# A change to a kernel

A Trainium2 kernel in raw Bass. Each change is traced through the code before it is run; then its result is given, and at the end why.

## The inputs

From the reference program:

~~~python
kernel_name = 'mk_decoder_postln_d1_seqx_r8_675d49'
~~~

The reference program's inputs, by name, type and shape:

~~~text
x: float32 [4, 256, 256]
itok_BxS_13_99985: int32 [4, 256]
ctx_2048: float32 [4, 256, 256]
L0_attn_q_proj: float32 [256, 256]
L0_attn_k_proj: float32 [256, 256]
L0_attn_v_proj: float32 [256, 256]
L0_attn_o_proj: float32 [256, 256]
L0_ffn_Wr: float32 [256, 4]
L0_ffn_br: float32 [4]
L0_ffn_Wg: float32 [4, 256, 1024]
L0_ffn_Wu: float32 [4, 256, 1024]
L0_ffn_Wd: float32 [4, 1024, 256]
~~~

## The kernel

This version passes the check below. Parts that the changes do not touch are left out, as marked.

~~~python
from contextlib import ExitStack
import numpy as np
import concourse.bass as bass
import concourse.mybir as mybir
F32, F16, BF16, I32 = mybir.dt.float32, mybir.dt.float16, mybir.dt.bfloat16, mybir.dt.int32
ALU, ACT, AX = mybir.AluOpType, mybir.ActivationFunctionType, mybir.AxisListType
P = 128
B, S, D = 4, 256, 256
H, DK = 16, 16
E, F = 4, 1024
T = B * S
NT = T // P
TB = S // P
# ... lines 14 to 16 left out
NA = NT - TB
NSA = NA + E - 1
DENSE_AT = (3, 6)
assert NSA + TB == NS and len(DENSE_AT) == TB
G = 4
NG = H // G
PAIRS = H // 2
STEPS = B * NG
AHEAD = NG + 1
EARLY = STEPS - AHEAD - 2
SLOT = 64
# ... lines 28 to 30 left out
VW = DK + 1
VROW = H * VW + HEAD - VW + 1
ROW = D + 2
VOCAB_PART = 12500 // E
W_SCALE = 256.0
# ... lines 36 to 39 left out
PARTS = ((0, 6), (6, NS))
# ... lines 41 to 45 left out
CH = 1024
NCTX = E * NK * D // CH
EW = 2 * NK * F + NF * D
NCH = NCTX + E * EW // CH
RING = 4
LATE = 7
WINDOW = 3
WARM_START, WARM_GAP, WARM_END = 30, 8, 5
DOWN = 2 * NK * F
def build(nc, x_tok, xT, ids, wqkvT, woT, ctxT, Wr, br, Wf, out):
    ctx = ExitStack()
    with ctx:
        def sb(name, shape, dt):
            return ctx.enter_context(nc.sbuf_tensor(name, shape, dt))
        def sem(name):
            return ctx.enter_context(nc.semaphore(name))
# ... lines 62 to 67 left out
        X1 = sb("X1", [P, NT, ROW], F32)
# ... lines 69 to 71 left out
        before = sb("before", [P, P], F16)
# ... lines 73 to 111 left out
        mv = sb("mv", [P, 2, 2], F32)
# ... lines 113 to 117 left out
        at = [0]
# ... lines 119 to 139 left out
        QT = [QT0, QT1, wf_hi[:, tail:tail + H * S].rearrange("p (h t) -> p h t", h=H)]
        KT = [KT0, KT1, wf_hi[:, tail + H * S:].rearrange("p (h t) -> p h t", h=PAIRS)]
        Vs = carve([NT, VROW], F32)
        Pf = [carve([3, G * P], F32) for _ in range(2)]
        OS = [carve([S], F32) for _ in range(RINGO)]
# ... lines 145 to 151 left out
        Mn = [carve([TB * H], F16) for _ in range(2)]
        mT = [carve([TB * H], F16) for _ in range(2)]
        at[0] = 0
        XS = carve([NS, ROW], F32)
        a_hi = [carve([NK, P], F16) for _ in range(2)]
        a_lo = [carve([NK, P], F16) for _ in range(2)]
        x2T = carve([NK, P], F32)
        res = [carve([D], F32) for _ in range(2)]
# ... lines 160 to 163 left out
        fin = [carve([D], F32) for _ in range(2)]
        first_hi = [carve([NF, P], F16)]
        first_lo = [carve([NF, P], F16)]
        assert at[0] <= early_end
        at[0] = early_end
# ... lines 169 to 172 left out
        assert at[0] <= batch_end
        at[0] = batch_end
        late = [carve([CH], F32) for _ in range(LATE)]
        assert at[0] <= on_end
# ... lines 177 to 187 left out
        sorted3 = nc.dram_tensor("sorted3", [NR3, ROW], F32, kind="Internal").ap()
        in_ids, in_wo, in_xtok, in_r = (sem(n) for n in ("in_ids", "in_wo", "in_xtok", "in_r"))
        in_wqkv = [sem(f"in_wqkv{k}") for k in range(NK)]
        in_xT = [sem(f"in_xT{b}") for b in range(B)]
        in_ch = [sem(f"in_ch{r}") for r in range(RING)]
        in_late = [sem(f"in_late{r}") for r in range(LATE)]
# ... lines 194 to 200 stand in the diff
            "s_rdy", "maxed", "mT_done", "m_row"))
        st_rdy, exped, av_rdy, o_sb, oS_rdy, o_norm = (sem(n) for n in (
            "st_rdy", "exped", "av_rdy", "o_sb", "oS_rdy", "o_norm"))
        oT_rdy, oT_hi, oT_lo, wo_rdy, res1, bn1, mv1, rs1, x1_rdy = (sem(n) for n in (
            "oT_rdy", "oT_hi", "oT_lo", "wo_rdy", "res1", "bn1", "mv1", "rs1", "x1_rdy"))
        link_v, link_g = sem("link_v"), sem("link_g")
        oh_rdy, cnt_rdy, cnt_sb, pos_rdy, tile_rdy = (sem(n) for n in ("oh_rdy", "cnt_rdy", "cnt_sb", "pos_rdy", "tile_rdy"))
        scat2, scat3 = sem("scat2"), sem("scat3")
        scat_out = [sem(f"scat_out{i}") for i in range(2)]
        ld2 = [sem(f"ld2_{i}") for i in range(NSA)]
        ld3 = [sem(f"ld3_{i}") for i in range(PEEL + 2)]
        a2T, a2hi, a2lo, z_rdy, sg2, h2, h2T, h2hi, h2lo, y2, r2, bn2, mv2, rs2, x2_rdy, x2T_rdy, x2T_sb, lg_rdy = (
            sem(n) for n in ("a2T", "a2hi", "a2lo", "z_rdy", "sg2", "h2", "h2T", "h2hi", "h2lo", "y2", "r2", "bn2", "mv2",
                             "rs2", "x2_rdy", "x2T_rdy", "x2T_sb", "lg_rdy"))
        lg_sb, ex_rdy, w_rdy, row_rdy = (sem(n) for n in ("lg_sb", "ex_rdy", "w_rdy", "row_rdy"))
        oT_last, oT_hi_last, oT_lo_last, id_rdy, pick_rdy, scat3_sent = (sem(n) for n in (
            "oT_last", "oT_hi_last", "oT_lo_last", "id_rdy", "pick_rdy", "scat3_sent"))
        bz, bsg, bh, bhT, bhhi, bhlo = (sem(n) for n in ("bz", "bsg", "bh", "bhT", "bhhi", "bhlo"))
        endT, end_hi, end_lo = sem("endT"), sem("end_hi"), sem("end_lo")
        a3T, a3hi, a3lo, gu_a, gu_b, sg3, h3, h3T, h3hi, h3lo, y3, r3, bn3, mv3, ve3, xrow_rdy, rs3, f3 = (
            sem(n) for n in ("a3T", "a3hi", "a3lo", "gu_a", "gu_b", "sg3", "h3", "h3T", "h3hi", "h3lo", "y3",
# ... lines 222 to 227 left out
        def back_bank(b, qt):
            return (4, 5)[qt] if b == B - 1 else 7
        def project_at(b):
            return 3 if b < B - 1 else 2
# ... lines 232 to 237 left out
        def chunk_dst(c, hi):
            if c < NCTX:
                return (ctx_hi if hi else ctx_lo)[:, c * CH:(c + 1) * CH]
            c -= NCTX
            return (wf_hi if hi else wf_lo)[:, c * CH:(c + 1) * CH]
        def chunk_src(c):
            return ring[:, (c % RING) * CH:(c % RING + 1) * CH]
        xT_st = ring[:, 0:NK * T].rearrange("p (k t) -> p k t", k=NK)
        wqkv_st = ring[:, NK * T:NK * (T + 3 * D)].rearrange("p (k n) -> p k n", k=NK)
# ... lines 247 to 267 stand in the diff
            return i - dense_before(i)
        def dense_of(i):
            return dense_before(i) if i in DENSE_AT else None
        def sorted_of(i):
            return sorted_before(i) if i not in DENSE_AT else None
        def dense_h(j, e):
            return hh[:, e * D:(e + 1) * D]
        def staged(n):
            if n >= NCH - LATE:
                return late[n - (NCH - LATE)], in_late[n - (NCH - LATE)], 16
            r = n % RING
            return ring[:, r * CH:(r + 1) * CH], in_ch[r], 16 * (n // RING + 1)
        block = ctx.enter_context(nc.Block())
        @block.sync
        def _(sp):
            sp.dma_start(ids_sb[:, :], ids).then_inc(in_ids, 16)
            sp.dma_start(xT_st[:, :, 0:S], xT[:, :, 0:S]).then_inc(in_xT[0], 16)
            for k in range(NK):
                sp.dma_start(wqkv_st[:, k], wqkvT[:, k]).then_inc(in_wqkv[k], 16)
            for b in range(1, B):
                sp.dma_start(xT_st[:, :, b * S:(b + 1) * S], xT[:, :, b * S:(b + 1) * S]).then_inc(in_xT[b], 16)
            sp.dma_start(wo_st, woT).then_inc(in_wo, 16)
            sp.dma_start(X1[:, :, 0:D], x_tok).then_inc(in_xtok, 16)
            sp.dma_start(wr_sb[:, :, :], Wr).then_inc(in_r, 16)
            sp.dma_start(br_sb[:, :], br.partition_broadcast(P)).then_inc(in_r, 16)
            sp.wait_ge(fillrow, 1)
            for scratch, rows in ((sorted2, NSA * P), (sorted3, NR3)):
                sp.dma_start(scratch.rearrange("(n p) d -> p n d", p=P),
                             fill[:, :].unsqueeze(1).to_broadcast([P, rows // P, ROW])).then_inc(filled, 16)
            def load(n):
                if n < RING:
                    if n * CH < NK * T:
                        sp.wait_ge(x_lo, B)
                    else:
                        sp.wait_ge(w_lo, NK + 1)
# ... lines 303 to 309 stand in the diff
                dst, arrived, _ = staged(n)
                sp.dma_start(dst, src).then_inc(arrived, 16)
            def max_rows(b):
                sp.wait_ge(mT_done, b + 1)
                if b == 0:
                    sp.wait_ge(const_z, 1)
                    sp.wait_ge(const_q2, 2)
                row = 3 * DK
                rows = QT[b % 3][row:row + 1, :, :].rearrange("o h (t k r) -> o k (h t) r", t=TB, r=32)
                for k in range(4):
                    sp.dma_start(rows[:, k], mT[b % 2][32 * k:32 * (k + 1), :]).then_inc(m_row, 16)
            max_rows(0)
            n = used = 0
            for step in range(STEPS):
                if step % NG == NG - 2 and step + NG + 2 < STEPS:
# ... lines 325 to 334 stand in the diff
                if k is not None:
                    sp.dma_start(XS[:, i, :], sorted2[k * P:(k + 1) * P, :]).then_inc(ld2[k], 16)
            while n < NCH:
                load(n)
                n += 1
            sp.wait_ge(row_rdy, 1)
            for i in range(NS):
                row = sp.value_load(row_i[0:1, i:i + 1], min_val=0, max_val=NR3 - P)
                if i == 0:
                    sp.wait_ge(scat3, 16 * NS)
                sp.dma_start(XS[:, i, :], sorted3[bass.ds(row, P), :]).then_inc(ld3[min(i, PEEL + 1)], 16)
        @block.gpsimd
        def _(pool):
# ... lines 348 to 378 left out
            g.memset(Vs[:, :, 0:H * VW].rearrange("p t (h c) -> p t h c", c=VW)[:, :, :, DK], 1.0)
# ... lines 380 to 383 left out
            g.affine_select(out=maskS[:, :, :], in_=maskS[:, :, :], compare_op=ALU.is_ge, fill=NEG,
                            base=0, pattern=[[0, G], [-1, P]], channel_multiplier=1).then_inc(const_m, 1)
# ... lines 386 to 389 left out
            g.affine_select(out=maskT[:, :, :], in_=maskT[:, :, :], compare_op=ALU.is_ge, fill=NEG,
                            base=0, pattern=[[0, G], [1, P]], channel_multiplier=-1).then_inc(const_m, 1)
            pool.wait_ge(const_m, 2)
            link(g.memset(QT[2][SLOT:P, 0::2, :].bitcast(F32), 0.0))
            g.memset(QT[2][0:SLOT, 1::2, :].bitcast(F32), 0.0).then_inc(const_q2, 1)
            link(g.memset(QT[1][SLOT:P, 0::2, :].bitcast(F32), 0.0))
            g.memset(QT[1][0:SLOT, 1::2, :].bitcast(F32), 0.0).then_inc(const_q2, 1)
# ... lines 397 to 400 left out
            g.memset(X1[:, :, D + 1:D + 2], 0.0)
            link(g.iota(X1[:, :, D], pattern=[[P, NT]], base=0, channel_multiplier=1,
                        allow_small_or_imprecise_dtypes=True))
            def inv_std(var, n, out_sem):
                link(g.tensor_scalar(veps[:, 0:n], var, EPS, None, ALU.add))
                g.tensor_tensor(rstd[:, 0:n], veps[:, 0:n], minus_half[:, 0:n], ALU.pow).then_inc(out_sem, 1)
            def scatter2(b):
                for j in range(TB):
                    tt = TB * b + j
                    pool.wait_ge(x1_rdy, tt + 1)
# ... lines 411 to 427 stand in the diff
                link(g.tensor_scalar(veps[:, j:j + 1], mv[:, j, 1:2], EPS, None, ALU.add))
                g.tensor_tensor(rstd[:, j:j + 1], veps[:, j:j + 1], minus_half[:, 0:1], ALU.pow).then_inc(rs1, 1)
            def inv_std2(i):
                pool.wait_ge(mv2, i + 1)
                link(g.tensor_scalar(veps[:, i % 2:i % 2 + 1], mv[:, i % 2, 1:2], EPS, None, ALU.add))
                g.tensor_tensor(rstd[:, i % 2:i % 2 + 1], veps[:, i % 2:i % 2 + 1], minus_half[:, 0:1],
                                ALU.pow).then_inc(rs2, 1)
            def scatter3(part, i):
                pool.wait_ge(pos_rdy, part + 2)
                pool.wait_ge(w_rdy, part + 1)
                g.indirect_dma_start(sorted3[:, :], bass.IndirectOffsetOnAxis(ap=pos_i[:, i:i + 1], axis=0),
                                     XS[:, i, :], None, bounds_check=NR3 - 1,
# ... lines 440 to 446 left out
            for part, (first, last) in enumerate(PARTS):
                for i in range(max(first, 2), last):
                    scatter3(part, i)
            g.memset(veps[:, :], 0.0).then_inc(scat3_sent, 1)
            def back(i, p):
                pool.wait_ge(mv3, i + 1)
                g.tensor_scalar(veps[:, p:p + 1], mv[:, p, 1:2], EPS, None, ALU.add).then_inc(ve3, 1)
# ... lines 454 to 464 left out
        def _(act):
            a = nc.scalar
            def split_hi(n):
                src, arrived, value = staged(n)
                act.wait_ge(arrived, value)
                if ORDER[n] < NCTX:
                    act.wait_ge(proj_v, NT)
                a.activation(chunk_dst(ORDER[n], True), src, ACT.Copy, scale=W_SCALE).then_inc(c_hi, 1)
            def x_split(b):
                act.wait_ge(in_xT[b], 16)
                a.activation(xTv_hi[:, :, b * S:(b + 1) * S], xT_st[:, :, b * S:(b + 1) * S],
                             ACT.Copy).then_inc(x_hi, 1)
            def proj_hi(tt):
# ... lines 478 to 485 left out
                rep = [P, H, 2, DK]
                a.activation(Ks[j][:, :, 0:3:2, :], qk[:, 1].unsqueeze(2).to_broadcast(rep), ACT.Copy,
                             scale=1 / W_SCALE).then_inc(qkv_hi, 1)
                a.activation(Qs[j][:, :, 0:2, :], qk[:, 0].unsqueeze(2).to_broadcast(rep), ACT.Copy,
                             scale=1 / W_SCALE).then_inc(qkv_hi, 1)
                act.wait_ge(proj_v, tt + 1)
                a.activation(v_heads(tt)[:, :, 0:DK],
                             ps[:, bank_v(tt), 0:D].rearrange("p (h c) -> p h c", h=H), ACT.Copy,
                             scale=1 / W_SCALE).then_inc(qkv_hi, 1)
            def q_odds(tt):
                b, j = divmod(tt, TB)
                act.wait_ge(qT_rdy, tt + 1)
                a.activation(QT[b % 3][SLOT:P, 1::2, j * P:(j + 1) * P],
                             ps16(bank_qT(tt), slice(SLOT, P)).rearrange("p (h t) -> p h t", h=PAIRS),
                             ACT.Copy).then_inc(q_odd, 1)
            x_split(0)
            for k in range(NK):
                act.wait_ge(in_wqkv[k], 16)
                a.activation(wqkv_hi[:, k], wqkv_st[:, k], ACT.Copy, scale=W_SCALE).then_inc(w_hi, 1)
            x_split(1)
            def exps(b, g):
                n = NG * b + g
                act.wait_ge(st_rdy, 2 * n + 1)
                if n >= 2:
                    act.wait_ge(av_rdy, n - 1)
                a.activation(Pf[n % 2][:, 0], ps[:, 3, :], ACT.Exp, scale=DK ** -0.5).then_inc(exped, 1)
                act.wait_ge(st_rdy, 2 * n + 2)
                a.activation(Pf[n % 2][:, 1:3], ps[:, 4:6, :], ACT.Exp, scale=DK ** -0.5).then_inc(exped, 1)
            def o_copy(n):
                act.wait_ge(av_rdy, n + 1)
                if n >= RINGO:
                    act.wait_ge(oS_rdy, TB * ((n - RINGO) // NG + 1))
# ... lines 518 to 534 left out
            act.wait_ge(in_wo, 16)
            a.activation(wo_hi, wo_st, ACT.Copy, scale=W_SCALE).then_inc(w_hi, 1)
            n = 0
            for step in range(STEPS):
                b, g = divmod(step, NG)
                if step >= 2:
                    o_copy(step - 2)
# ... lines 542 to 548 stand in the diff
                    o_hi(b - 1)
                if step == 0:
                    proj_hi(2 * TB)
                    exps(0, 1)
# ... lines 553 to 559 stand in the diff
                    proj_hi(projected_at(step))
            o_copy(STEPS - 2)
            o_copy(STEPS - 1)
            for j in range(TB):
                act.wait_ge(oT_last, j + 1)
                a.activation(OT_hi[:, j], ps[:, LAST_T[j], 0:D].rearrange("p (k t) -> p k t", k=NK),
                             ACT.Copy).then_inc(oT_hi_last, 1)
            a.activation(sg_s[:, 0:1], identF[:, 0:1], ACT.Silu)
            def exps_router(part):
                first, last = PARTS[part]
                act.wait_ge(lg_sb, part + 1)
                a.activation(ex[:, first:last, :], lg[:, first:last, :], ACT.Exp).then_inc(ex_rdy, 1)
            for s in range(NS + 5):
                if s < NS:
                    act.wait_ge(a2T, s + 1)
                    if s >= 2:
                        act.wait_ge(z_rdy, sorted_before(s - 1))
                        if dense_of(s - 2) is not None:
# ... lines 578 to 589 left out
                if k is not None:
# ... lines 591 to 593 left out
                    a.activation(sg_s, ps[:, 1, 0:D], ACT.Silu, scale=1 / W_SCALE).then_inc(sg2, 1)
                if j is not None:
                    split_hi(n)
                    n += 1
                    for half in range(2):
# ... lines 599 to 601 left out
                        a.activation(sg[:, half * 512:(half + 1) * 512], ps[:, (1, 7)[half], :], ACT.Silu,
                                     scale=1 / W_SCALE).then_inc(bsg, 1)
                i = s - 2
                k, j = (sorted_of(i), dense_of(i)) if 0 <= i < NS else (None, None)
                if k is not None:
                    act.wait_ge(h2T, k + 1)
                    if k >= 1:
                        act.wait_ge(y2, max(p for p in range(i) if p not in DENSE_AT) + 1)
                    a.activation(hs_hi, ps[:, 2, 0:D].rearrange("p (k t) -> p k t", k=NK),
                                 ACT.Copy).then_inc(h2hi, 1)
                if j is not None:
# ... lines 613 to 639 left out
            def silu(i, half):
# ... lines 641 to 643 left out
                a.activation(sg[:, half * 512:(half + 1) * 512], ps[:, 2 * half, :], ACT.Silu,
                             scale=1 / W_SCALE).then_inc(sg3, 1)
# ... lines 646 to 651 left out
            def tile(i, p, first=False, last=False, splits=((), ())):
                if not isinstance(i, int):
                    x_row(i + 1)
                silu(i, 0)
                if not first:
                    h_hi3(i - 1)
                if not last:
                    x_hi3(i + 1, 1 - p)
                for c in splits[0]:
                    split_hi(c)
                silu(i, 1)
                for c in splits[1]:
                    split_hi(c)
# ... lines 665 to 668 left out
            for i in range(PEEL):
                splits = ENDING[i + 1] if i + 1 < len(ENDING) else (0, 0)
# ... lines 671 to 684 left out
        def _(dve):
# ... lines 686 to 691 left out
            def split_lo(n):
                dve.wait_ge(c_hi, n + 1)
                v.scalar_tensor_tensor(out=chunk_dst(ORDER[n], False), in0=staged(n)[0], scalar=W_SCALE,
                                       in1=chunk_dst(ORDER[n], True), op0=ALU.mult,
                                       op1=ALU.subtract).then_inc(c_lo, 1)
# ... lines 697 to 714 left out
            def slots():
# ... lines 716 to 723 left out
                v.tensor_copy(pos_i[:, 0:NA], pos[:, 0:NA]).then_inc(pos_rdy, 1)
            def logits(part):
# ... lines 726 to 729 left out
                dve.wait_ge(id_rdy, TB)
# ... lines 731 to 734 left out
                v.tensor_tensor(lg[:, r, :], lg[:, r, :], top[:, r].unsqueeze(2).to_broadcast([P, n, E]),
                                ALU.subtract).then_inc(lg_sb, 1)
            def top_expert(part):
# ... lines 738 to 746 left out
                v.tensor_tensor(oh[:, r, :], ohf[:, r, :], valid[:, r].unsqueeze(2).to_broadcast([P, n, E]),
                                ALU.mult).then_inc(oh_rdy, 1)
            def top_weight(part):
# ... lines 750 to 754 left out
                v.tensor_scalar(XS[:, r, D + 1], top[:, r], 1 / W_SCALE, None, ALU.mult).then_inc(w_rdy, 1)
            def places(part):
                first, last = PARTS[part]
                r, n = slice(first, last), last - first
                dve.wait_ge(cnt_rdy, part + 2)
                dve.wait_ge(scat2, 16 * NA)
# ... lines 761 to 770 left out
                v.tensor_tensor(pos_i[:, r], pos[:, r], off[:, r], ALU.add).then_inc(pos_rdy, 1)
# ... lines 772 to 783 left out
            v.tensor_tensor(oh[:, 0:NA, :].rearrange("p i e -> p e i"), ge[:, 0:E, 0:NA], ge[:, 1:E + 1, 0:NA],
                            ALU.subtract).then_inc(oh_rdy, 1)
            link(v.tensor_tensor(pick[:, :, :], ge[:, 0:E, NA:NT], ge[:, 1:E + 1, NA:NT], ALU.subtract))
            v.tensor_scalar(pick[:, :, :], pick[:, :, :], 1 / W_SCALE, None, ALU.mult).then_inc(pick_rdy, 1)
            def x_low(b):
                dve.wait_ge(x_hi, b + 1)
                t = slice(b * S, (b + 1) * S)
                v.tensor_tensor(xTv_lo[:, :, t], xT_st[:, :, t], xTv_hi[:, :, t], ALU.subtract).then_inc(x_lo, 1)
            x_low(0)
            for k in range(NK):
                dve.wait_ge(w_hi, k + 1)
                v.scalar_tensor_tensor(out=wqkv_lo[:, k], in0=wqkv_st[:, k], scalar=W_SCALE, in1=wqkv_hi[:, k],
                                       op0=ALU.mult, op1=ALU.subtract).then_inc(w_lo, 1)
            counts()
            v.memset(QT[0][SLOT:P, 0::2, :].bitcast(F32), 0.0)
            v.memset(QT[0][0:SLOT, 1::2, :].bitcast(F32), 0.0).then_inc(const_z, 1)
# ... lines 800 to 804 left out
            def proj_lo(tt):
                j = tt % 2
                qk = ps[:, bank_qk(tt), :].rearrange("p (s h c) -> p s h c", s=2, h=H)
                for lo, src, hi in ((
# ... lines 809 to 811 left out
                    v.scalar_tensor_tensor(out=lo, in0=src, scalar=1 / W_SCALE, in1=hi,
                                           op0=ALU.mult, op1=ALU.subtract).then_inc(qkv_lo, 1)
# ... lines 814 to 836 left out
            def max_T(b):
                dve.wait_ge(maxed, 2 * NG * (b + 1))
# ... lines 839 to 841 left out
            def outputs(b, qt):
# ... lines 843 to 847 left out
                v.tensor_tensor(On[:, qt, :].rearrange("p (h c) -> p h c", c=DK), o[:, :, 0:DK],
                                Or[:, qt, :].unsqueeze(2).to_broadcast([P, H, DK]), ALU.mult).then_inc(o_norm, 1)
            def o_lo(b):
# ... lines 851 to 853 left out
                v.tensor_tensor(OT_lo, ps[:, 7, :].rearrange("p (j k t) -> p j k t", j=TB, k=NK), OT_hi,
                                ALU.subtract).then_inc(oT_lo, 1)
            def residual(b):
                for j in range(TB):
# ... lines 858 to 860 left out
                    v.scalar_tensor_tensor(out=X1[:, tt, 0:D], in0=ps[:, 7, j * D:(j + 1) * D], scalar=1 / W_SCALE,
                                           in1=X1[:, tt, 0:D], op0=ALU.mult, op1=ALU.add).then_inc(res1, 1)
            def stats1(b):
                for j in range(TB):
                    tt = TB * b + j
                    dve.wait_ge(res1, tt + 1)
                    v.bn_stats(st[:, j, :], X1[:, tt, 0:D]).then_inc(bn1, 1)
                for j in range(TB):
                    tt = TB * b + j
                    dve.wait_ge(bn1, tt + 1)
                    if b >= 1 and j == 0:
                        dve.wait_ge(rs1, b)
                    v.bn_aggr(mv[:, j, :], st[:, j, :]).then_inc(mv1, 1)
            def norm1(b):
                dve.wait_ge(rs1, b + 1)
                for j in range(TB):
                    tt = TB * b + j
                    dve.wait_ge(mv1, tt + 1)
                    v.tensor_scalar(X1[:, tt, 0:D], X1[:, tt, 0:D], mv[:, j, 0:1], rstd[:, j:j + 1],
                                    ALU.subtract, ALU.mult).then_inc(x1_rdy, 1)
# ... lines 881 to 896 left out
            dve.wait_ge(w_hi, NK + 1)
            v.scalar_tensor_tensor(out=wo_lo, in0=wo_st, scalar=W_SCALE, in1=wo_hi,
                                   op0=ALU.mult, op1=ALU.subtract).then_inc(w_lo, 1)
            proj_lo(2 * TB)
            n = 0
            for step in range(STEPS):
                b, g = divmod(step, NG)
                if b >= 1 and g == 1:
                    outputs(b - 1, 0)
                    if step + AHEAD < STEPS:
                        maxima(*divmod(step + AHEAD, NG), between=lambda: outputs(b - 1, 1))
                    else:
                        outputs(b - 1, 1)
                elif step + AHEAD < STEPS and step != EARLY + 1:
                    maxima(*divmod(step + AHEAD, NG))
                if step == EARLY:
                    maxima(B - 1, NG - 1)
                    max_T(B - 1)
                if g == 2 and b + 1 < B - 1:
                    max_T(b + 1)
                if b >= 1:
                    if g == project_at(b):
                        residual(b - 1)
                        stats1(b - 1)
                    elif g == 0 and b >= 2:
                        norm1(b - 2)
                    elif b == B - 1 and g == 3:
# ... lines 924 to 936 stand in the diff
            outputs(B - 1, 0)
            outputs(B - 1, 1)
            for j in range(TB):
                dve.wait_ge(oT_hi_last, j + 1)
                if j == 0:
                    dve.wait_ge(wo_rdy, TB * (B - 1))
                v.tensor_tensor(OT_lo[:, j], ps[:, LAST_T[j], 0:D].rearrange("p (k t) -> p k t", k=NK), OT_hi[:, j],
                                ALU.subtract).then_inc(oT_lo_last, 1)
            def last_residual(j):
                tt = NT - TB + j
                dve.wait_ge(wo_rdy, tt + 1)
                v.scalar_tensor_tensor(out=X1[:, tt, 0:D], in0=ps[:, LAST_O[j], 0:D], scalar=1 / W_SCALE,
                                       in1=X1[:, tt, 0:D], op0=ALU.mult, op1=ALU.add).then_inc(res1, 1)
                dve.wait_ge(res1, tt + 1)
                v.bn_stats(st[:, j, :], X1[:, tt, 0:D]).then_inc(bn1, 1)
            def last_mean(j):
                tt = NT - TB + j
                dve.wait_ge(bn1, tt + 1)
                v.bn_aggr(mv[:, j, :], st[:, j, :]).then_inc(mv1, 1)
            def last_norm(j):
                dve.wait_ge(rs1, B + j)
                v.tensor_scalar(XS[:, DENSE_AT[j], 0:D], X1[:, NA + j, 0:D], mv[:, j, 0:1], rstd[:, j:j + 1],
                                ALU.subtract, ALU.mult).then_inc(x1_rdy, 1)
# ... lines 960 to 962 left out
            def dense_low(j, half):
                dve.wait_ge(bhhi, 2 * j + half + 1)
                v.tensor_tensor(h_lo[:, 4 * half:4 * half + 4], ps[:, (2, 7)[half], :].rearrange("p (k t) -> p k t", t=P),
                                h_hi[:, 4 * half:4 * half + 4], ALU.subtract).then_inc(bhlo, 1)
            inv = 1 / W_SCALE
            for s in range(NS + 5):
                for part, (_, last) in enumerate(PARTS[:-1]):
# ... lines 970 to 975 left out
                if s < NS:
                    dve.wait_ge(a2hi, s + 1)
                    v.tensor_tensor(a_lo[s % 2], ps[:, 0, 0:D].rearrange("p (k t) -> p k t", k=NK),
                                    a_hi[s % 2], ALU.subtract).then_inc(a2lo, 1)
# ... lines 980 to 983 left out
                if k is not None:
# ... lines 985 to 987 left out
                    v.scalar_tensor_tensor(out=hh_s, in0=ps[:, 1, 0:D], scalar=inv, in1=sg_s,
                                           op0=ALU.mult, op1=ALU.mult).then_inc(h2, 1)
                if j is not None:
                    split_lo(n)
# ... lines 992 to 1004 left out
                if k is not None:
                    dve.wait_ge(h2hi, k + 1)
                    v.tensor_tensor(hs_lo, ps[:, 2, 0:D].rearrange("p (k t) -> p k t", k=NK),
                                    hs_hi, ALU.subtract).then_inc(h2lo, 1)
# ... lines 1009 to 1012 left out
                if j in DENSE_AT:
                    split_lo(n)
                    n += 1
                if 0 <= j < NS:
# ... lines 1017 to 1019 left out
                    v.scalar_tensor_tensor(out=res[j % 2], in0=ps[:, (3, 4)[j % 2], 0:D], scalar=inv,
                                           in1=XS[:, j, 0:D], op0=ALU.mult, op1=ALU.add).then_inc(r2, 1)
                i = s - 4
                if 0 <= i < NS:
                    dve.wait_ge(rs2, i + 1)
                    v.tensor_scalar(XS[:, i, 0:D], res[i % 2], mv[:, i % 2, 0:1], rstd[:, i % 2:i % 2 + 1],
                                    ALU.subtract, ALU.mult).then_inc(x2_rdy, 1)
                if 0 <= j < NS:
# ... lines 1028 to 1030 left out
                    v.bn_aggr(mv[:, j % 2, :], st[:, j % 2, :]).then_inc(mv2, 1)
# ... lines 1032 to 1039 left out
            for _ in range(WINDOW):
                split_lo(n)
                n += 1
            def x_lo3(i, p):
                dve.wait_ge(a3hi, i + 1)
                v.tensor_tensor(a_lo[p], ps[:, 6, 0:D].rearrange("p (k t) -> p k t", k=NK),
                                a_hi[p], ALU.subtract).then_inc(a3lo, 1)
            def gated(i, half):
# ... lines 1048 to 1050 left out
                v.scalar_tensor_tensor(out=hh[:, half * 512:(half + 1) * 512], in0=ps[:, 2 * half + 1, :], scalar=inv,
                                       in1=sg[:, half * 512:(half + 1) * 512],
                                       op0=ALU.mult, op1=ALU.mult).then_inc(h3, 1)
            def h_lo3(i):
                dve.wait_ge(h3hi, i + 1)
                hi, lo = h_of(i)
                v.tensor_tensor(lo, ps[:, 4:6, :].rearrange("p c (k t) -> p (c k) t", t=P), hi,
                                ALU.subtract).then_inc(h3lo, 1)
            def statistics(i, p, scattered):
                row = XS[:, bass.ds(i, 1), :].rearrange("p o d -> p (o d)")
                dve.wait_ge(y3, i + 1)
                if scattered is not None:
                    dve.wait_ge(scat_out[p], 16 * scattered)
                v.scalar_tensor_tensor(out=res[p], in0=ps[:, 7, 0:D], scalar=row[:, D + 1:D + 2],
                                       in1=row[:, 0:D], op0=ALU.mult, op1=ALU.add).then_inc(r3, 1)
                dve.wait_ge(r3, i + 1)
                v.bn_stats(st[:, p, :], res[p]).then_inc(bn3, 1)
                dve.wait_ge(bn3, i + 1)
                v.tensor_copy(out_i[:, p:p + 1], row[:, D:D + 1])
                v.bn_aggr(mv[:, p, :], st[:, p, :]).then_inc(mv3, 1)
            def finish(i, p):
                dve.wait_ge(rs3, i + 1)
# ... lines 1073 to 1079 stand in the diff
                if not last:
# ... lines 1081 to 1086 stand in the diff
            def ending(i, p, scattered=None):
                statistics(i, p, scattered)
                finish(i, p)
            x_lo3(0, 0)
            for _ in range(ENDING[0][0]):
                split_lo(n)
# ... lines 1093 to 1104 stand in the diff
                    tile(2 * it + PEEL + p, p)
                    ending(2 * it + PEEL + p - 1, 1 - p, it + (PEEL + p - 1) // 2)
            tile(NS - 1, 0, last=True)
            statistics(NS - 2, 1, (NS - 2) // 2)
            for c in range(2):
                dve.wait_ge(end_hi, c + 1)
                v.tensor_tensor(h_lo[:, 4 * c:4 * c + 4], ps[:, 4 + c, :].rearrange("p (k t) -> p k t", t=P),
                                h_hi[:, 4 * c:4 * c + 4], ALU.subtract).then_inc(end_lo, 1)
            finish(NS - 2, 1)
            statistics(NS - 1, 0, (NS - 1) // 2)
            finish(NS - 1, 0)
        @block.tensor
        def _(pe):
            t = nc.tensor
            def count(bank, first, last):
                n = (last - first) * E
                onehot = oh[:, first:last, :].rearrange("p i e -> p (i e)")
                t.matmul(ps[:, bank, 0:n], before[:, :], onehot, start=True, stop=True)
                t.matmul(ps[:, bank, 256:256 + n], ones[:, :], onehot, start=True, stop=True).then_inc(cnt_rdy, 1)
            def three(dst, x_h, x_l, w_h, w_l, nk):
                for k in range(nk):
                    for m, (xs, ws) in enumerate(((x_h, w_h), (x_h, w_l), (x_l, w_h))):
                        last = t.matmul(dst, xs(k), ws(k), start=(k == 0 and m == 0), stop=(k == nk - 1 and m == 2))
                return last
            def keep_warm(n, moving, bank=6):
                for _ in range(n):
# ... lines 1131 to 1133 left out
            count(7, 0, NA)
# ... lines 1135 to 1159 left out
            def scores(b, g):
                n = NG * b + g
                q, k = QT[b % 3], KT[b % 3]
# ... lines 1163 to 1170 left out
                if g == 0:
# ... lines 1172 to 1174 left out
                    if b >= 3:
                        pe.wait_ge(row_z, 1)
# ... lines 1177 to 1192 left out
            def scores_T(b, g):
# ... lines 1194 to 1197 left out
                for bank, kt, qt in ((3, 0, 0), (4, 0, 1), (5, 1, 1)):
# ... lines 1199 to 1211 left out
                    if bank != 4:
                        last.then_inc(st_rdy, 1)
            def values(n):
# ... lines 1215 to 1218 left out
                for kt in range(TB):
                    for i in range(G):
                        at_ = (G * g + i) * VW
# ... lines 1222 to 1225 left out
            def out_S(b, qt):
                pe.wait_ge(o_sb, NG * (b + 1))
# ... lines 1228 to 1246 left out
            def out_project(b):
                pe.wait_ge(oT_lo, b + 1)
                if b == 0:
                    pe.wait_ge(w_lo, NK + 1)
# ... lines 1251 to 1257 left out
            pe.wait_ge(x_lo, 1)
            pe.wait_ge(w_lo, NK)
# ... lines 1260 to 1263 left out
            pe.wait_ge(x_lo, 2)
# ... lines 1265 to 1277 left out
            for step in range(STEPS):
# ... lines 1279 to 1288 left out
                if step == 0:
                    scores(1, 0)
                    pe.wait_ge(x_lo, 3)
                    pe.wait_ge(maxed, 2 * NG + 1)
# ... lines 1293 to 1304 left out
                if step == EARLY:
                    scores(B - 1, NG - 1)
                if 1 <= b < B - 1 and g == project_at(b):
                    out_project(b - 1)
                if stacked_at(step) is not None:
                    pe.wait_ge(maxed, 2 * (step + AHEAD) + 1)
                    stack_T(stacked_at(step))
                if projected_at(step) is not None:
                    pe.wait_ge(x_lo, projected_at(step) // TB + 1)
                    pe.wait_ge(maxed, 2 * (step + AHEAD) + 1)
                    qkv(projected_at(step))
            values(STEPS - 1)
            out_S(B - 1, 0)
            out_S(B - 1, 1)
            for j in range(TB):
                if j == 0:
                    pe.wait_ge(o_norm, TB * B - 1)
                    pe.wait_ge(res1, NT - TB)
                else:
                    pe.wait_ge(o_norm, TB * B)
# ... lines 1325 to 1342 left out
            for s in range(NS + 5):
                if s < NS:
                    k = sorted_of(s)
                    if k is not None:
                        pe.wait_ge(ld2[k], 16)
                    else:
                        pe.wait_ge(x1_rdy, NA + dense_of(s) + 1)
                    if s >= 1:
                        pe.wait_ge(a2lo, s)
                    for k in range(NK):
                        last = t.transpose(ps[:, 0, k * P:(k + 1) * P], XS[:, s, k * P:(k + 1) * P], identF[:, :])
                    last.then_inc(a2T, 1)
                i = s - 5
                if 0 <= i < NS:
                    pe.wait_ge(x2_rdy, i + 1)
                    if i >= 1:
                        pe.wait_ge(x2T_sb, i)
                    for k in range(NK):
                        last = t.transpose(ps[:, 5, k * P:(k + 1) * P], XS[:, i, k * P:(k + 1) * P], identF[:, :])
                    last.then_inc(x2T_rdy, 1)
                i = s - 1
                k, j = (sorted_of(i), dense_of(i)) if 0 <= i < NS else (None, None)
# ... lines 1365 to 1371 stand in the diff
                        pe.wait_ge(bh, 2 * dense_before(i) - 1)
                if k is not None:
                    three(ps[:, 1, 0:D], lambda k: a_hi[i % 2][:, k], lambda k: a_lo[i % 2][:, k],
                          lambda c: selected(ctx_hi, c, experts[k]), lambda c: selected(ctx_lo, c, experts[k]),
                          NK).then_inc(z_rdy, 1)
                if j is not None:
# ... lines 1378 to 1386 left out
                if i >= 1 and i < NS:
                    if dense_of(i - 1) is None:
# ... lines 1389 to 1391 left out
                if k is not None:
# ... lines 1393 to 1396 left out
                if j is not None:
# ... lines 1398 to 1405 left out
                if k is not None:
# ... lines 1407 to 1410 left out
                if j is not None:
                    for c in range(NF):
                        if c % 4 == 0:
                            pe.wait_ge(bhlo, 2 * j + c // 4 + 1)
                        for m, (xs, ws) in enumerate(((h_hi, ctx_hi), (h_hi, ctx_lo), (h_lo, ctx_hi))):
# ... lines 1416 to 1419 left out
                if 0 <= i < NS:
# ... lines 1421 to 1423 left out
                    part = sum(i >= last for _, last in PARTS)
# ... lines 1425 to 1429 left out
                for part, (first, last) in enumerate(PARTS[:-1]):
                    if s == last + 5:
                        pe.wait_ge(oh_rdy, part + 2)
                        count(PART_BANK[part], first, last)
# ... lines 1434 to 1437 left out
            def x_T3(i):
                if isinstance(i, int):
                    pe.wait_ge(ld3[i], 16)
                    rows = XS[:, i, :]
# ... lines 1442 to 1449 left out
            def gate_up(p, half, expert):
                for n in range(2):
                    at_ = lambda k, n=n: expert * EW + (n * NK + k) * F + half * 512
                    last = three(ps[:, 2 * half + n, :], lambda k: a_hi[p][:, k], lambda k: a_lo[p][:, k],
                                 lambda k: wf_hi[:, bass.ds(at_(k), 512)],
                                 lambda k: wf_lo[:, bass.ds(at_(k), 512)], NK)
# ... lines 1456 to 1460 left out
                for k in range(NF):
                    last = t.transpose(ps[:, 4 + k // 4, (k % 4) * P:(k % 4 + 1) * P], hh[:, k * P:(k + 1) * P],
                                       identF[:, :])
                last.then_inc(h3T, 1)
            def down(i, expert):
                pe.wait_ge(h3lo, i + 1)
# ... lines 1467 to 1473 stand in the diff
                      lambda k: wf_lo[:, bass.ds(expert * EW + DOWN + k * D, D)], NF).then_inc(y3, 1)
            def tile(i, p, first=False, last=False, behind=None):
                expert = expert_of(i)
                pe.wait_ge(a3lo, i + 1)
                if not first:
                    pe.wait_ge(h3, 2 * i)
                gate_up(p, 0, expert)
                if not first:
                    h_T3(i - 1)
                if not last:
                    x_T3(i + 1)
                if behind is not None:
                    down(*behind)
                gate_up(p, 1, expert)
                return expert
            pe.wait_ge(pos_rdy, len(PARTS) + 1)
            keep_warm(2 * WARM_GAP, wf_hi[:, 0:512])
# ... lines 1491 to 1497 stand in the diff
            first = [tile(0, 0, first=True), tile(1, 1), tile(2, 0)]
            down(0, first[0])
            tile(3, 1, behind=(1, first[1]))
            down(2, first[2])
            with pe.Fori(0, LOOPS) as it:
                expert = tile(2 * it + PEEL, 0)
# ... lines 1504 to 1518 left out
            for k in range(NF):
                if k % 4 == 0:
                    pe.wait_ge(end_lo, k // 4 + 1)
                for m, (xs, ws) in enumerate(((h_hi, wf_hi), (h_hi, wf_lo), (h_lo, wf_hi))):
# ... lines 1523 to 1525 left out
def kernel(x, itok_BxS_13_99985, ctx_2048, L0_attn_q_proj, L0_attn_k_proj, L0_attn_v_proj, L0_attn_o_proj,
# ... lines 1527 to 1556 left out
    return r.results[0]["out"].reshape(B, S, D)
~~~

## The check

Each version is built for the chip and then run in the instruction-level simulator with its race detector on. The run must end, and the outputs must be finite and agree with the reference within bounds. A version can fail by a data race, a semaphore race, a deadlock, NaN or inf, wrong values, a read of memory that it has not written, or a refusal by the build. The simulator fills memory that was never written with NaN and refuses most reads of bytes that still belong to an earlier tile.

## Change 1, to the kernel above

~~~diff
--- before.py
+++ after.py
@@ -194,7 +194,8 @@
         const_z, const_r, const_s, const_m, const_q2, row_z, fillrow = (sem(n) for n in (
             "const_z", "const_r", "const_s", "const_m", "const_q2", "row_z", "fillrow"))
         filled = sem("filled")
-        w_hi, w_lo, x_hi, x_lo, c_hi, c_lo = (sem(n) for n in ("w_hi", "w_lo", "x_hi", "x_lo", "c_hi", "c_lo"))
+        w_hi, w_lo, x_hi, x_lo, c_hi, c_lo, p_wide, p_lo = (sem(n) for n in (
+            "w_hi", "w_lo", "x_hi", "x_lo", "c_hi", "c_lo", "p_wide", "p_lo"))
         proj_qk, proj_v, qkv_hi, qkv_lo = (sem(n) for n in ("proj_qk", "proj_v", "qkv_hi", "qkv_lo"))
         kT_rdy, qT_rdy, kT_done, q_even, q_odd = (sem(n) for n in ("kT_rdy", "qT_rdy", "kT_done", "q_even", "q_odd"))
         s_rdy, maxed, mT_done, m_row = (sem(n) for n in (
@@ -247,21 +248,27 @@
         wo_st = ring[:, NK * (T + 3 * D):NK * (T + 4 * D)].rearrange("p (k n) -> p k n", k=NK)
         xTv_hi = xT_hi[:, :].rearrange("p (k t) -> p k t", k=NK)
         xTv_lo = xT_lo[:, :].rearrange("p (k t) -> p k t", k=NK)
-        ATT_LO = (0, 1, 1, 1, 1, 0, 1, 1, 1, 0, 1, 1, 0, 2, 0, 0)
-        ATT_CHUNKS = sum(ATT_LO)
+        SPLITS = ("", "V", "G", "V", "G", "G", "G", "V", "V", "G", "GV", "V", "", "VG", "V", "")
+        ATT_CHUNKS = sum(map(len, SPLITS))
+        BY_POOL = [n for n, owner in enumerate("".join(SPLITS)) if owner == "G"]
         RING_CHUNKS = NCH - LATE
         EC = EW // CH
         GU = 2 * NK * F // CH
         BETWEEN = 2 * TB
-        ENDING = ((2,), (1, 1), (1, 1), (1, 1))
-        assert len(ATT_LO) == STEPS and ATT_CHUNKS + BETWEEN + WINDOW + sum(map(sum, ENDING)) == NCH
-        assert NCH - sum(map(sum, ENDING)) <= RING_CHUNKS < NCH - sum(map(sum, ENDING)) + RING
+        ENDING = ((0,), (0, 2), (0, 2))
+        assert len(SPLITS) == STEPS and ATT_CHUNKS + BETWEEN + WINDOW + sum(map(sum, ENDING)) == NCH
+        assert RING_CHUNKS < NCH - sum(map(sum, ENDING)) + RING
         CTX_AT = 8
         ORDER = [NCTX + e * EC + c for e in range(E) for c in range(GU)]
         ORDER = ORDER[:CTX_AT] + list(range(NCTX)) + ORDER[CTX_AT:]
         GATES = len(ORDER)
         ORDER += [NCTX + e * EC + c for e in range(E) for c in range(GU, EC)]
-        assert sorted(ORDER) == list(range(NCH)) and ATT_CHUNKS <= CTX_AT + NCTX + (E - 2) * GU // 2
+        assert sorted(ORDER) == list(range(NCH))
+        def split_by_pool(n):
+            return sum(k < n for k in BY_POOL)
+        def lo_done(n):
+            by_pool = split_by_pool(n + 1)
+            return (p_lo, by_pool) if n in BY_POOL else (c_lo, n + 1 - by_pool)
         def dense_before(i):
             return sum(at < i for at in DENSE_AT)
         def sorted_before(i):
@@ -303,7 +310,7 @@
                 elif n >= NCH - LATE:
                     sp.wait_ge(res1, NT)
                 else:
-                    sp.wait_ge(c_lo, n - RING + 1)
+                    sp.wait_ge(*lo_done(n - RING))
                 c = ORDER[n]
                 src = (ctxT[:, c * CH:(c + 1) * CH] if c < NCTX else
                        Wf[:, (c - NCTX) * CH:(c - NCTX + 1) * CH])
@@ -325,10 +332,10 @@
                     max_rows(step // NG + 1)
                 elif step == EARLY:
                     max_rows(B - 1)
-                used += ATT_LO[step]
                 while n < min(used + RING, RING_CHUNKS):
                     load(n)
                     n += 1
+                used += len(SPLITS[step])
             sp.wait_ge(scat2, 16 * NA)
             for i in range(NS):
                 k = sorted_of(i)
@@ -411,17 +418,36 @@
                     g.indirect_dma_start(sorted2[:, :], bass.IndirectOffsetOnAxis(ap=pos_i[:, tt:tt + 1], axis=0),
                                          X1[:, tt, :], None, bounds_check=NSA * P - 1,
                                          oob_is_err=False).then_inc(scat2, 16)
-            pool.wait_ge(st_rdy, 2 * NG)
-            g.memset(QT[0][DK * 2:SLOT, 1::2, :].bitcast(F32), 0.0).then_inc(row_z, 1)
-            pool.wait_ge(filled, 32)
-            pool.wait_ge(pos_rdy, 1)
-            for b in range(B - 1):
-                pool.wait_ge(mv1, TB * (b + 1))
-                inv_std(mv[:, :, 1], TB, rs1)
-                if b == 1:
-                    for j, at_ in enumerate(DENSE_AT):
-                        g.tensor_copy(XS[:, at_, D:D + 2], X1[:, NA + j, D:D + 2]).then_inc(id_rdy, 1)
-                scatter2(b)
+            def split_lo(n):
+                wide = staged(n)[0]
+                pool.wait_ge(c_hi, n + 1)
+                g.tensor_scalar(wide, wide, W_SCALE, None, ALU.mult).then_inc(p_wide, 1)
+                pool.wait_ge(p_wide, BY_POOL.index(n) + 1)
+                g.tensor_tensor(chunk_dst(ORDER[n], False), wide, chunk_dst(ORDER[n], True),
+                                ALU.subtract).then_inc(p_lo, 1)
+            n = 0
+            for step in range(STEPS):
+                b, group = divmod(step, NG)
+                if step == NG:
+                    pool.wait_ge(st_rdy, 2 * NG)
+                    pool.wait_ge(p_lo, split_by_pool(n))
+                    g.memset(QT[0][DK * 2:SLOT, 1::2, :].bitcast(F32), 0.0).then_inc(row_z, 1)
+                if b >= 2 and group == 0 or step == STEPS - 1:
+                    done = B - 2 if step == STEPS - 1 else b - 2
+                    pool.wait_ge(mv1, TB * (done + 1))
+                    inv_std(mv[:, :, 1], TB, rs1)
+                    if done == 1:
+                        for j, at_ in enumerate(DENSE_AT):
+                            g.tensor_copy(XS[:, at_, D:D + 2], X1[:, NA + j, D:D + 2]).then_inc(id_rdy, 1)
+                for owner in SPLITS[step]:
+                    if owner == "G":
+                        split_lo(n)
+                    n += 1
+                if b >= 2 and group == 0 or step == STEPS - 1:
+                    if done == 0:
+                        pool.wait_ge(filled, 32)
+                        pool.wait_ge(pos_rdy, 1)
+                    scatter2(done)
             for j in range(TB):
                 tt = NA + j
                 pool.wait_ge(mv1, tt + 1)
@@ -542,7 +568,7 @@
                 if step != 1:
                     exps(b, g)
                 if b == B - 1 and g == 1:
-                    for _ in range(ATT_LO[step]):
+                    for _ in SPLITS[step]:
                         split_hi(n)
                         n += 1
                 if b >= 1 and g == 1:
@@ -553,7 +579,7 @@
                 if stacked_at(step) is not None:
                     q_odds(stacked_at(step))
                 if not (b == B - 1 and g == 1):
-                    for _ in range(ATT_LO[step]):
+                    for _ in SPLITS[step]:
                         split_hi(n)
                         n += 1
                 if projected_at(step) is not None:
@@ -924,13 +950,11 @@
                         norm1(b - 1)
                 if stacked_at(step) is not None:
                     stacks(stacked_at(step))
-                for _ in range(min(1, ATT_LO[step])):
-                    split_lo(n)
-                    n += 1
                 if b >= 1 and g == 1:
                     o_lo(b - 1)
-                for _ in range(ATT_LO[step] - 1):
-                    split_lo(n)
+                for owner in SPLITS[step]:
+                    if owner == "V":
+                        split_lo(n)
                     n += 1
                 if projected_at(step) is not None:
                     proj_lo(projected_at(step))
@@ -1073,7 +1097,7 @@
                 dve.wait_ge(mv3, i + 1)
                 v.tensor_scalar(fin[p], res[p], mv[:, p, 0:1], rstd[:, p:p + 1],
                                 ALU.subtract, ALU.mult).then_inc(f3, 1)
-            def tile(i, p, first=False, last=False, splits=((), ())):
+            def tile(i, p, first=False, last=False, splits=((), ()), behind=None):
                 gated(i, 0)
                 if not first:
                     h_lo3(i - 1)
@@ -1081,6 +1105,8 @@
                     x_lo3(i + 1, 1 - p)
                 for c in splits[0]:
                     split_lo(c)
+                if behind is not None:
+                    statistics(*behind)
                 gated(i, 1)
                 for c in splits[1]:
                     split_lo(c)
@@ -1093,12 +1119,13 @@
                 n += 1
             for i in range(PEEL):
                 splits = ENDING[i + 1] if i + 1 < len(ENDING) else (0, 0)
-                tile(i, i % 2, first=i == 0, splits=[range(n, n + splits[0]), range(n + splits[0], n + sum(splits))])
+                tile(i, i % 2, first=i == 0, splits=[range(n, n + splits[0]), range(n + splits[0], n + sum(splits))],
+                     behind=(1, 1, None) if i == 3 else None)
                 n += sum(splits)
                 if i == 2:
                     ending(0, 0)
             assert n == NCH
-            ending(1, 1)
+            finish(1, 1)
             ending(2, 0, 1)
             with dve.Fori(0, LOOPS) as it:
                 for p in range(2):
@@ -1365,7 +1392,8 @@
                 if k is not None or j is not None:
                     pe.wait_ge(a2lo, i + 1)
                     if i == 0:
-                        pe.wait_ge(c_lo, CTX_AT + NCTX)
+                        pe.wait_ge(p_lo, split_by_pool(CTX_AT + NCTX))
+                        pe.wait_ge(c_lo, CTX_AT + NCTX - split_by_pool(CTX_AT + NCTX))
                     elif dense_of(i - 1) is None:
                         pe.wait_ge(h2, sorted_before(i))
                     else:
@@ -1467,7 +1495,8 @@
                 if not (isinstance(i, int) and i < 1):
                     pe.wait_ge(mv3, i)
                 else:
-                    pe.wait_ge(c_lo, NCH)
+                    pe.wait_ge(p_lo, split_by_pool(NCH))
+                    pe.wait_ge(c_lo, NCH - split_by_pool(NCH))
                 hi, lo = h_of(i)
                 three(ps[:, 7, 0:D], lambda k: hi[:, k], lambda k: lo[:, k],
                       lambda k: wf_hi[:, bass.ds(expert * EW + DOWN + k * D, D)],
@@ -1491,7 +1520,8 @@
             pe.wait_ge(scat3, 16 * NS)
             keep_warm(WARM_GAP // 2 + 2, wf_hi[:, 0:512])
             pe.wait_ge(tile_rdy, 2)
-            pe.wait_ge(c_lo, GATES)
+            pe.wait_ge(p_lo, split_by_pool(GATES))
+            pe.wait_ge(c_lo, GATES - split_by_pool(GATES))
             pe.wait_ge(lg_sb, len(PARTS))
             x_T3(0)
             keep_warm(WARM_GAP // 2, wf_hi[:, 0:512], bank=4)
~~~

### Trace

1. Hunks in order.
- Semaphores `p_wide`, `p_lo` are added.
- `ATT_LO` becomes `SPLITS`; new `BY_POOL`, `split_by_pool`, `lo_done`; `ENDING` shrinks; two asserts loosen.
- `load(n)` waits on `lo_done(n - RING)`.
- SP moves `used +=` behind the load loop.
- Pool gains `split_lo` (writes `ring`, `wf_lo`, `ctx_lo`); the `row_z` memset, `inv_std`, `id_rdy` copies and `scatter2` move into a step loop.
- ACT loops over `SPLITS[step]`, twice.
- DVE splits only "V" chunks, now after `o_lo`.
- DVE `tile` gains `behind`; `statistics(1, 1, None)` moves into tile 3 (bank 7, `res[1]`, `mv3`); `ending(1, 1)` becomes `finish(1, 1)`.
- Three PE waits on `c_lo` become `p_lo` plus `c_lo` pairs.

2. Constants. `NK` is left out; the 256-wide rearranges of `D` by `k=NK` give 2. `hh[:, k * P:...]` over `F` gives `NF` = 8. Then `NCTX` = 2, `EW` = 6144, `NCH` = 26, `RING_CHUNKS` = 19, `GATES` = 18, `STEPS` = 16. The old sum 12+4+3+8 gives 27, not 26. Recounting `ATT_LO`: 0+1+1+1+1+0+1+1+1+0+1+1+0+2 = 11, so 11+4+3+8 = 26, which agrees. New: `SPLITS` has 16 entries and joins to V G V G G G V V G G V V V G V, 15 chunks; 15+4+3+4 = 26. `19 < 26 - 4 + 4` holds. `BY_POOL` = [1,3,4,5,8,9,13], so `p_lo` ends at 7 and `c_lo` at 19.

3. Chunk per step: 0 at step 1, 1 at 2, 2 at 3, 3 at 4, 4 at 5, 5 at 6, 6 at 7, 7 at 8, 8 at 9, 9 and 10 at 10, 11 at 11, 12 and 13 at 13, 14 at 14.

4. Ring reuse. Does `load(n)` wait for the last user of slot n%4? `load(4)`: chunk 0, (`c_lo`, 1). `load(5)`: chunk 1, (`p_lo`, 1). `load(6)`: chunk 2, `split_by_pool(3)` = 1, (`c_lo`, 2), the second V chunk. `load(13)`: chunk 9, (`p_lo`, 6). `load(18)`: chunk 14, (`c_lo`, 15-7 = 8), the eighth V chunk. Each names the final reader, and that reader followed `c_hi`, so ACT's read is covered too.

5. PE waits. Ten chunks: `p_lo` 6, `c_lo` 4 (chunks 0,2,6,7). `GATES`: `p_lo` 7, `c_lo` 11 (eight V chunks plus 15,16,17). `NCH`: 7 and 19. All are reachable and exact.

6. Pool `split_lo`. `pool.wait_ge(c_hi, n + 1)` puts the in-place scale after ACT's read, which itself waited for the DMA. `p_wide` at `BY_POOL.index(n) + 1` orders the subtract after the scale. All operands are SBUF, so the PSUM ban on GpSimd is not touched. Multiplying by 256 is exact, so `wide - hi` equals the DVE result. `ORDER[8]`, `ORDER[9]` are the ctx chunks; ACT's `wait_ge(proj_v, NT)` precedes `c_hi` 9 and 10, so Pool's `ctx_lo` writes inherit it. Do destinations hit `QT[2]`/`KT[2]` in the tail of `wf_hi`? Chunk 13 lands in expert 2, columns 15360 to 16384 of 24576; `H*S` + `PAIRS*S` = 6144 puts the tail at 18432 if the rearranges fill it, which is expert 3. Its first chunk is 14, split by ACT at step 14, after `exps` at steps 12 and 13 waited on later `st_rdy` values than batch 2's. The `tail` line is left out.

7. Deadlock through SP. With `used` added late, step s loads up to used-before-s plus 4. Step 0 loads 0 to 3; step 2 runs `max_rows(1)` and then `load(4)`, waiting on step 1's chunk; step 3 `load(5)` waits on step 2's. Each load waits on a chunk split at an earlier step, and chunk 4 is first needed at step 5. `EARLY` = 9: `max_rows(3)` follows `load(11)` at step 8, which waits on chunk 6 (step 7). Step 10 takes no `max_rows`, as 16 < 16 fails. Step 15 has `used` 15 and loads up to 18. No cycle appears on SP.

8. Deadlock through Pool. Step 8: waits `mv1` ≥ 2, from DVE step 7 (`project_at(1)` = 3); `inv_std`; `scatter2(0)` waits `x1_rdy`, from `norm1(0)` at DVE step 8, which needs only `rs1` 1. Then chunks 8, 9 at steps 9, 10. Step 12: `mv1` ≥ 4 from DVE step 11, `scatter2(1)` after `norm1(1)` at step 12. Chunk 13 at step 13. Step 15: `done` = 2, `mv1` ≥ 6 from DVE step 14 (`project_at(3)` = 2), `norm1(2)` at DVE step 15. `row_z` comes at Pool step 4 after `p_lo` ≥ `split_by_pool(3)` = 1; PE needs it for `scores(3, 0)` at step 7. Pool's chunk 1 needs `c_hi` 2 from ACT step 2. Every wait points backwards in steps.

9. Removed block, waits that went with it. `st_rdy` 8 is kept. `filled` 32 and `pos_rdy` 1 now stand after the first `inv_std` but before `scatter2(0)`, which is what uses `sorted2` and `pos_i`. `mv1` values 2, 4, 6 are unchanged. The `id_rdy` copies keep their place after the second `inv_std`. Their target `XS` is carved from offset 0, over attention buffers; the carve lines are left out, and the new position only adds waits ahead of them.

10. Pool neighbours. The Trainium skill, GPSIMD Engine Reference, states that consecutive Pool instructions are no barrier across cores. Each core here keeps its own partitions, and neighbours touch disjoint tensors: ring and `wf_lo` against `veps`, `rstd`, `QT[0]`. `veps` rewrites are ordered through `mv1`, whose `bn_aggr` waits `rs1` b. Whether `link` counts issued Pool instructions is left out.

11. DVE step loop. `split_lo` now follows `o_lo`; its only wait is `c_hi`, which ACT raises without a new dependence on DVE. `o_lo` waits are left out.

12. Ending. Chunks 15 to 18 are `BETWEEN`, 19 to 21 `WINDOW` from `late`, gated by `res1` ≥ 8. Chunk 16, 17 write expert 3 gates long after attention. `ENDING[0][0]` = 0; tile 0 splits 22, 23 after its second half, tile 1 splits 24, 25. PE `down(0)` needs `c_lo` 19, raised in DVE tile 1, before `h_lo3(1)` in tile 2. ACT lines using `ENDING` are mostly left out; the printed one matches. The assert that held `ATT_CHUNKS` to 14 is gone: chunk 14, expert 3's first, is now split during attention, as step 6 traced.

13. `behind`. PE tile 3 runs `gate_up(0)`, `h_T3(2)`, `x_T3(4)`, `down(1)`, `gate_up(1)`. DVE tile 3 runs `gated(3,0)`, `h_lo3(2)`, `x_lo3(4)`, `statistics(1)`, `gated(3,1)`. `statistics` waits `y3` ≥ 2; `down(1)` needs `mv3` ≥ 1 from `ending(0, 0)` after tile 2 and `h3lo` 2. No cycle. Bank 7 is next written by `down(2)` after `mv3` ≥ 2, raised by this `bn_aggr`. Counts of `r3`, `bn3`, `mv3` stay in order 0, 1, 2. `finish(1, 1)` waits `rs3` and `mv3` ≥ 2. This assumes `PEEL` = 4, as PE's four tiles indicate.

14. Forecast. No fault was found in the printed lines. The riskiest new access is Pool's in-place scaling of a ring slot, between ACT's read and the next DMA. It is closed by `pool.wait_ge(c_hi, n + 1)` before it and `sp.wait_ge(*lo_done(n - RING))` after it. The version is expected to pass; residual risk lies in buffer aliasing that is left out.

Verdict before the run: it passes the check (chance of passing: 66 in 100).

### Result

The version failed with a data race.

~~~text
RaceCondition: Serialization hazard (Pool instruction with Q7 core 0 writing SBUF partitions 32-47 then Pool instruction with Q7 core 2 writing SBUF partitions 32-47): the earlier instruction is Pool instruction #46 and engine Pool is only synchronized with Pool instructions through #45 when the current instruction issues; two Q7 cores both reading, or both writing, the same 16 SBUF partitions at the same time can corrupt data and hang the Pool engine (seen on trn2 hardware). Make the Pool engine wait for the earlier instruction's completion before it issues the current one.
Earlier instruction:
I-374 :  PL Memset wait:S[p_lo]>=1 out=[dt.float32@arena_set+594816:[[18376, 32], [256, 8], [1, 128]]] mode=Const constant=0  update:S[row_z]++1
Current instruction:
I-376 :  PL TensorScalarPtr wait:S[c_hi]>=4 out=[dt.float32@ring_set+3072:[[4096, 128], [1, 1024]]] in=[dt.float32@ring_set+3072:[[4096, 128], [1, 1024]], 256] op0=AluOpType.mult reverse0=False op1=AluOpType.bypass reverse1=False apply_transpose=False is_tensor_scalar_addr=False is_scalar_tensor_tensor=False is_tensor_tensor_scan=False negate_second_output=False  update:S[p_wide]++1
~~~

## Trying a fix

The `row_z` memset writes `QT[0][DK * 2:SLOT, 1::2, :]`, partitions 32 to 63. Q7 cores are counted from the operand's start partition, so core 0 writes partitions 32-47. At Pool step 4 `n` is 3, and `SPLITS[4]` is "G", so the next instruction is `split_lo(3)`'s scale on all 128 partitions, where core 2 writes 32-47. Its wait, `c_hi` at least 4, does not cover memset #46; the memset's own `p_lo` wait covers only the preceding side. Step 10 wrongly gave each core its own partitions. The change's step loop put this split behind the memset, whose next Pool compute formerly stood behind the batch's `mv1` wait. Pool must wait for `row_z` 1 before that split. Directly after the memset, the wait covers every follower. The other printed Pool operands in the new loop start at partition 0.

~~~diff
--- before.py
+++ after.py
@@ -433,4 +433,5 @@
                     pool.wait_ge(p_lo, split_by_pool(n))
                     g.memset(QT[0][DK * 2:SLOT, 1::2, :].bitcast(F32), 0.0).then_inc(row_z, 1)
+                    pool.wait_ge(row_z, 1)
                 if b >= 2 and group == 0 or step == STEPS - 1:
                     done = B - 2 if step == STEPS - 1 else b - 2
~~~

Pool cannot issue the scale of chunk 3 until memset #46 has completed, so cores 0 and 2 no longer meet on partitions 32-47. `row_z` is raised by that memset alone in the printed lines, and it stands before the wait, so no cycle arises and no count moves. The main risk is a second fault hidden behind this one: Pool's earlier writes of `wf_lo` and `ctx_lo`, or ACT's `ENDING` lines, rest on code left out. Chance of passing: 80 in 100.

The patched version passed the check.

The run confirms that the wait closes the reported hazard and that no second fault stops the simulator check; the patched version was not run on a chip. The patch cures the fault. It gives up only the overlap of the memset with the Pool instructions behind it. No other printed place needs mending.

## Why change 1 failed

The deciding rule comes from the message: two Q7 cores must not both write, or both read, the same 16 partitions at once, even in different tensors as here. Before the change `mv1` ≥ 2 likely implied `row_z` through PE's `pe.wait_ge(row_z, 1)` and the work behind it; the call order is partly left out. The message reports corruption and hangs seen on trn2.

The trace in hindsight. Step 10 went wrong: "Each core here keeps its own partitions, and neighbours touch disjoint tensors". It assumed a fixed core mapping without working out `DK * 2:SLOT` as 32:64, and it took disjoint bytes as enough.

The printed code held a sign. The change added `pool.wait_ge(p_lo, split_by_pool(n))` before the memset, although the subtract it waits for writes `wf_lo`, not `QT[0]`. The memset was fenced in front and not behind. The setup also wraps the `QT[2][SLOT:P]` and `QT[1][SLOT:P]` memsets in `link`.

Step 9 said the `mv1` values "are unchanged" and missed that no `mv1` wait stands between the memset and the next Pool compute any more.

Step 7 miscounts: step 8 has `used` = 7 and ends at `load(10)`, which is the load that waits on chunk 6, not `load(11)`. Its conclusion stands. Step 8 closes too strongly with "Every wait points backwards in steps": by its own list Pool step 2 waits on ACT step 2, and `scatter2` at steps 8, 12 and 15 waits on `norm1` at the same DVE step. It also says that `norm1(0)` "needs only `rs1` 1", while the printed `norm1` waits for `mv1` too; those increments come from DVE step 7. None of the listed waits points forward, and the patched version ran to its end, so the finding of no deadlock is not hurt.

To carry over. When a change gives a Pool compute instruction a new Pool compute neighbour, work out the partition ranges that both write and that both read, and count the Q7 cores from each operand's start partition. If different cores would both write, or both read, the same 16 partitions, check that a completion wait, direct or through other engines, or an explicit drain of Pool stands between the two, even when the tensors differ. Ranges that overlap but start at the same partition give each 16 partitions to the same core, and this rule asks for no wait there.
